# A change to a kernel

A Trainium2 kernel in Tile for eight cores. Each change is traced through the code before it is run; then its result is given, and at the end why.

## The reference

~~~python
import numpy as np
import jax
import jax.numpy as jnp
def _softmax(x, axis=-1):
    return jax.nn.softmax(x, axis=axis)
def _gelu(x):
    return jax.nn.gelu(x, approximate=True)
def _silu(x):
    return jax.nn.silu(x)
def _sigmoid(x):
    return jax.nn.sigmoid(x)
def _layernorm(x, axis=-1, eps=1e-05):
    m = jnp.mean(x, axis=axis, keepdims=True)
    v = jnp.var(x, axis=axis, keepdims=True)
    return (x - m) / jnp.sqrt(v + eps)
def _scatter_add(tgt, idx, src, axis=0):
    return tgt.at[idx].add(src)
def _segment_sum(src, seg, n):
    return jax.ops.segment_sum(src, seg, n)
kernel_name = 'mk_adj_preln_d2_adj_r2_d24bcc'
def setup_float32(seed: int=0):
    np.random.seed(seed)
    _w = jnp.asarray
    def _rec_inputs():
        import jax
        import jax.numpy as jnp
        _gk = jax.random.key(0)
        x = -0.000929 + 1 * jax.random.normal(jax.random.fold_in(_gk, 1), (8192, 64), jnp.float32)
        _a = jax.random.bernoulli(jax.random.fold_in(_gk, 2), 0.000976562, (8192, 8192))
        _a = jnp.logical_or(_a, jnp.eye(8192, dtype=bool))
        _af = _a.astype(jnp.float32)
        _af = _af * jax.random.uniform(jax.random.fold_in(_gk, 3), (8192, 8192), jnp.float32, 0.05, 1)
        adj = _af
        return (x, adj)
    x, adj = _rec_inputs()
    def _L0_gnn_setup():
        import jax, jax.numpy as jnp
        import numpy as np
        P_DROP = 0.1
        key = jax.random.key(0)
        k1, k2, k3 = jax.random.split(key, 3)
        N, D = (8192, 64)
        x = jax.random.normal(k1, (N, D), dtype=jnp.float32)
        adj = jax.random.uniform(k2, (N, N), dtype=jnp.float32)
        u = jax.random.uniform(k3, (N, D), dtype=jnp.float32)
        return {'x': x, 'adj': adj, 'u': u}
    _L0_gnn_all = _L0_gnn_setup()
    _L0_gnn_in = {k: v for k, v in _L0_gnn_all.items() if k in ('u',)}
    del _L0_gnn_all
    def _L1_gnn_setup():
        import jax, jax.numpy as jnp
        import numpy as np
        HOP = 2
        N = 8192
        HIDDEN = 64
        key = jax.random.key(0)
        k1, k2, k3 = jax.random.split(key, 3)
        user_embs = jax.random.normal(k1, (N, HIDDEN), dtype=jnp.float32)
        adj = jax.random.uniform(k2, (N, N), dtype=jnp.float32)
        limit = float(np.sqrt(6.0 / (2 * HIDDEN + HIDDEN)))
        W = jax.random.uniform(k3, (HOP, 2 * HIDDEN, HIDDEN), dtype=jnp.float32, minval=-limit, maxval=limit)
        return {'user_embs': user_embs, 'adj': adj, 'W': W}
    _L1_gnn_all = _L1_gnn_setup()
    _L1_gnn_in = {k: v for k, v in _L1_gnn_all.items() if k in ('W',)}
    del _L1_gnn_all
    return {'x': x, 'adj': adj, 'L0_gnn_u': _L0_gnn_in['u'], 'L1_gnn_W': _L1_gnn_in['W']}
def reference_float32(x, adj, L0_gnn_u, L1_gnn_W):
    import jax
    import jax.numpy as jnp
    def _L0_gnn_ref(x, adj, u):
        import jax, jax.numpy as jnp
        import numpy as np
        P_DROP = 0.1
        keep = (u >= P_DROP).astype(x.dtype)
        x_drop = x * keep / (1.0 - P_DROP)
        return jnp.matmul(adj, x_drop)
    def _L1_gnn_ref(user_embs, adj, W):
        import jax, jax.numpy as jnp
        import numpy as np
        HOP = 2
        N = 8192
        HIDDEN = 64
        x = user_embs
        for k in range(HOP):
            agg = adj @ x
            x = jnp.tanh(jnp.concatenate([agg, x], axis=1) @ W[k])
        return x
    h = jnp.maximum(_layernorm(x, axis=-1), 0.0)
    x = x + _L0_gnn_ref(h, adj, L0_gnn_u)
    h = jnp.maximum(_layernorm(x, axis=-1), 0.0)
    x = x + _L1_gnn_ref(h, adj, L1_gnn_W)
    return x
_drawn_inputs = setup_float32
def setup_float32(seed=0):
    import zlib
    import numpy as np
    out = dict(_drawn_inputs(seed))
    spreads = {}
    factors = {}
    for name, (base, spread) in spreads.items():
        noise = np.random.default_rng([zlib.crc32(name.encode()), seed]).standard_normal(out[name].shape)
        drawn = base * np.exp(spread * noise) if base else spread * noise
        out[name] = jnp.asarray(drawn.astype(out[name].dtype))
    for name, factor in factors.items():
        out[name] = (out[name] * factor).astype(out[name].dtype)
    return out
def setup_inputs():
    return {k: jnp.asarray(v).astype(jnp.bfloat16) for k, v in setup_float32(0).items()}
def reference(**inputs):
    out = reference_float32(**{k: v.astype(jnp.float32) for k, v in inputs.items()})
    return jax.tree.map(lambda v: v.astype(jnp.bfloat16), out)
~~~

## The kernel

This version passes the check below.

~~~python
import concourse.bass as bass
from concourse import mybir
from concourse.masks import make_identity
BF = mybir.dt.bfloat16
F32 = mybir.dt.float32
ALU = mybir.AluOpType
ACTF = mybir.ActivationFunctionType
AXX = mybir.AxisListType.X
EPS = 1e-05
NB = 8
def colbase(v):
    return 512 * (v % 2) + 128 * (v // 2)
def input_shard_spec():
    rows = (("core_a", "core_b", "hbm"), None)
    return {"x": rows, "adj": rows, "L0_gnn_u": rows}
def kernel(tc, ins, outs):
    nc = tc.nc
    x, adj, u, W = ins["x"], ins["adj"], ins["L0_gnn_u"], ins["L1_gnn_W"]
    out = outs[0]
    groups = [list(range(8))]
    adj_v = adj.rearrange("(g x v) (c a j) -> v g a x c j", v=NB, x=32, a=4, c=8)
    adj_c = adj.rearrange("(g x v) (c a j) -> v c a x g j", v=NB, x=32, a=4, c=8)
    with (
        tc.sbuf_pool(name="sb", bufs=1) as sb,
        tc.sbuf_pool(name="ld", bufs=5) as ld,
        tc.sbuf_pool(name="wk", bufs=2) as wk,
        tc.psum_pool(name="ps", bufs=1) as ps,
    ):
        xin = sb.tile([128, NB, 64], BF, name="xin")
        uin = sb.tile([128, NB, 64], BF, name="uin")
        eps = sb.tile([128, 1], F32, name="eps")
        mhalf = sb.tile([128, 1], F32, name="mhalf")
        warm = sb.tile([128, 1], F32, name="warm")
        wall = sb.tile([128, 4, 128], BF, name="wall")
        w1s = sb.tile([128, 64], BF, name="w1s")
        w1a, w1b, w2a, w2b = (wall[:, k, :] for k in range(4))
        ident = sb.tile([128, 128], BF, name="ident")
        aT = sb.tile([128, 32, 1024], F32, name="aT")
        aTb = aT[:].bitcast(BF).rearrange("p w (i q) -> p w i q", q=2)
        h0mine = sb.tile([128, NB, 64], BF, name="h0mine")
        h1mine = sb.tile([128, NB, 64], BF, name="h1mine")
        g2mine = sb.tile([128, NB, 64], BF, name="g2mine")
        fin = sb.tile([128, NB, 64], BF, name="fin")
        x1 = sb.tile([128, NB, 64], F32, name="x1")
        th = sb.tile([128, NB, 64], F32, name="th")
        h0 = sb.tile([128, 8, NB, 64], BF, name="h0")
        h1 = [sb.tile([128, 8, 64], BF, name=f"h1_{v}") for v in range(NB)]
        g2 = [sb.tile([128, 8, 2, 64], BF, name=f"g2_{k}") for k in range(4)]
        res = [sb.tile([128, 8, 4, 64], BF, name=f"res_{k}") for k in range(2)]
        h1T = sb.tile([128, 4, 128], BF, name="h1T")
        h2T = sb.tile([128, 4, 128], BF, name="h2T")
        shared = [h0[:]] + [t[:] for t in h1] + [t[:] for t in g2] + [t[:] for t in res]
        with tc.collective(replica_groups=groups, shared_outs=shared, sems=19) as cc, tc.manual_schedule():
            def gather(k, dst, src, acquire):
                inc = cc.remote_dma_broadcast_einops(dst, src, remote_sem=cc.sems[k], repeat="R p f -> S p R f")
                cc.wait_inc(cc.sems[k], inc, acquire=[acquire])
            def rows(v, g, nc_):
                t = ld.tile([128, 2048], BF, name="t")
                for a in range(4):
                    nc.sync.dma_start(
                        out=t[32 * a:32 * a + 32, :256 * nc_].rearrange("p (c j) -> p c j", c=nc_), in_=adj_v[v, g, a][:, :nc_]
                    )
                c0 = colbase(v) + 32 * g
                nc.vector.transpose(
                    out=aT[:, :4 * nc_, c0:c0 + 32].rearrange("p (c b) i -> p c b i", b=4),
                    in_=t[:, :256 * nc_].bitcast(F32).rearrange("p (c y b) -> p c b y", c=nc_, b=4),
                )
            def cols(v, c, t, eng, parts):
                for a in parts:
                    eng.dma_start(out=t[32 * a:32 * a + 32], in_=adj_c[v, c, a])
            def cols_early(v):
                us = [ld.tile([128, 4, 256], BF, name="u", bufs=2) for _ in range(2)]
                cols(v, 6, us[0], nc.gpsimd, range(4))
                cols(v, 7, us[1], nc.gpsimd, range(2))
                return us
            def flip(t, v, c):
                nc.vector.transpose(
                    out=aT[:, 4 * c:4 * c + 4, colbase(v):colbase(v) + 128].rearrange("p b (g x) -> p g b x", x=32),
                    in_=t[:].bitcast(F32).rearrange("p g (y b) -> p g b y", b=4),
                )
            nc.sync.dma_start(out=xin[:], in_=x.rearrange("(p v) d -> p v d", v=NB))
            nc.sync.dma_start(out=uin[:], in_=u.rearrange("(p v) d -> p v d", v=NB))
            nc.vector.memset(eps[:], EPS)
            nc.vector.memset(wall[:], 0.0)
            nc.vector.memset(mhalf[:], -0.5)
            nc.scalar.activation(out=warm[:], in_=eps[:], func=ACTF.Sqrt)
            s1 = sb.tile([128, NB], F32, name="s1")
            s2 = sb.tile([128, NB], F32, name="s2")
            xc, sq = x1, th
            keep = sb.tile([128, NB, 64], F32, name="keep")
            nc.vector.tensor_reduce(out=s1[:], in_=xin[:], axis=AXX, op=ALU.add)
            nc.vector.tensor_scalar(out=s1[:], in0=s1[:], scalar1=1.0 / 64, scalar2=None, op0=ALU.mult)
            nc.vector.tensor_tensor(out=xc[:], in0=xin[:], in1=s1[:].unsqueeze(2).broadcast_to([128, NB, 64]), op=ALU.subtract)
            nc.scalar.activation(out=sq[:], in_=xc[:], func=ACTF.Square)
            nc.vector.tensor_scalar(out=keep[:], in0=uin[:], scalar1=0.1, scalar2=1.0 / (1.0 - 0.1), op0=ALU.is_ge, op1=ALU.mult)
            nc.vector.tensor_reduce(out=s2[:], in_=sq[:], axis=AXX, op=ALU.add)
            nc.scalar.activation(out=s2[:], in_=s2[:], func=ACTF.Sqrt, bias=eps[:], scale=1.0 / 64)
            nc.vector.scalar_tensor_tensor(out=keep[:], in0=xc[:], scalar=0.0, in1=keep[:], op0=ALU.max, op1=ALU.mult)
            nc.vector.reciprocal(out=s2[:], in_=s2[:])
            nc.vector.tensor_tensor(out=h0mine[:], in0=keep[:], in1=s2[:].unsqueeze(2).broadcast_to([128, NB, 64]), op=ALU.mult)
            make_identity(nc, ident[:])
            gather(0, h0[:].rearrange("p c v d -> p c (v d)"), h0mine[:].rearrange("p v d -> p (v d)"), h0[:])
            agg = [[ps.tile([128, 256], F32, name=f"agg{k}{h}") for h in range(2)] for k in range(2)]
            agg_open = set()
            done = set()
            def hop1(vis, vj, last=False):
                for k in range(2):
                    for h in range(2):
                        vv = sorted(v // 2 for v in vis if v % 2 == k and v // 4 == h)
                        if not vv:
                            continue
                        lo, hi = vv[0], vv[-1] + 1
                        assert hi - lo == len(vv)
                        for c in range(8):
                            col = c % 2
                            nc.tensor.matmul(
                                agg[k][h][64 * col:64 * col + 64, 128 * (lo - 2 * h):128 * (hi - 2 * h)],
                                h1[vj][:, c, :], aTb[:, 4 * c + vj // 2, 512 * k + 128 * lo:512 * k + 128 * hi, vj % 2],
                                start=(k, h, col) not in agg_open, stop=last and c >= 6,
                                tile_position=(0, 64 * col), skip_group_check=True,
                            )
                            agg_open.add((k, h, col))
                for vi in vis:
                    assert (vi, vj) not in done
                    done.add((vi, vj))
            def hop1g(v, vj, g0, g1, cs=range(8)):
                k, h = v % 2, v // 4
                r0, r1 = colbase(v) + 32 * g0, colbase(v) + 32 * g1
                off = 512 * k + 256 * h
                for c in cs:
                    col = c % 2
                    nc.tensor.matmul(
                        agg[k][h][64 * col:64 * col + 64, r0 - off:r1 - off], h1[vj][:, c, :], aTb[:, 4 * c + vj // 2, r0:r1, vj % 2],
                        start=False, stop=False, tile_position=(0, 64 * col), skip_group_check=True,
                    )
            aggS = [[sb.tile([128, 256], BF, name=f"aggS{k}{h}") for h in range(2)] for k in range(2)]
            def close(h):
                nc.vector.tensor_copy(out=aggS[0][h][:], in_=agg[0][h][:])
                nc.scalar.copy(out=aggS[1][h][:], in_=agg[1][h][:])
            ys = {}
            def hop0(v, c):
                if c == 0:
                    ys[v] = ps.tile([128, 64], F32, name="y", bufs=2)
                    nc.tensor.matmul(ys[v][:], ident[:], xin[:, v, :], start=True, stop=False)
                for s in range(NB):
                    nc.tensor.matmul(
                        ys[v][:], aTb[:, 4 * c + s // 2, colbase(v):colbase(v) + 128, s % 2], h0[:, c, s, :],
                        start=False, stop=(c == 7 and s == 7),
                    )
            def norm(v):
                y = ys[v]
                st = wk.tile([128, 6], F32, name="st")
                mv = wk.tile([128, 2], F32, name="mv")
                sd = wk.tile([128, 1], F32, name="sd")
                z = wk.tile([128, 64], F32, name="z")
                nc.vector.bn_stats(out=st[:], in_=y[:])
                nc.vector.bn_aggr(out=mv[:], in_=st[:])
                nc.vector.tensor_scalar(out=z[:], in0=y[:], scalar1=mv[:, 0:1], scalar2=0.0, op0=ALU.subtract, op1=ALU.max)
                nc.gpsimd.tensor_scalar(out=sd[:], in0=mv[:, 1:2], scalar1=EPS, scalar2=None, op0=ALU.add)
                nc.gpsimd.tensor_tensor(out=sd[:], in0=sd[:], in1=mhalf[:], op=ALU.pow)
                nc.gpsimd.tensor_tensor(out=h1mine[:, v, :], in0=z[:], in1=sd[:].broadcast_to([128, 64]), op=ALU.mult)
                gather(1 + v, h1[v][:], h1mine[:, v, :], h1[v][:])
                nc.scalar.copy(out=x1[:, v, :], in_=y[:])
            nl = {}
            def norm_last(v, part):
                y = ys[v]
                if part == 0:
                    st = wk.tile([128, 6], F32, name="st")
                    mv = wk.tile([128, 2], F32, name="mv")
                    sd = wk.tile([128, 1], F32, name="sd")
                    nc.vector.bn_stats(out=st[:], in_=y[:])
                    nc.vector.bn_aggr(out=mv[:], in_=st[:])
                    nc.scalar.activation(out=sd[:], in_=mv[:, 1:2], func=ACTF.Sqrt, bias=eps[:])
                    nc.scalar.copy(out=x1[:, v, :], in_=y[:])
                    nl[v] = mv, sd
                else:
                    mv, sd = nl[v]
                    z = wk.tile([128, 64], F32, name="z")
                    nc.vector.tensor_scalar(out=z[:], in0=y[:], scalar1=mv[:, 0:1], scalar2=0.0, op0=ALU.subtract, op1=ALU.max)
                    nc.vector.reciprocal(out=sd[:], in_=sd[:])
                    nc.vector.tensor_scalar(out=h1mine[:, v, :], in0=z[:], scalar1=sd[:], scalar2=None, op0=ALU.mult)
                    gather(1 + v, h1[v][:], h1mine[:, v, :], h1[v][:])
            def halves(out, lhsT, rhs, **kw):
                for k in range(2):
                    m = slice(64 * k, 64 * k + 64)
                    nc.tensor.matmul(out[m], lhsT[:, m], rhs, tile_position=(0, 64 * k), skip_group_check=True, **kw)
            def full(out, lhsT, rhs, **kw):
                nc.tensor.matmul(out, lhsT, rhs, skip_group_check=True, **kw)
            def flip_h1(vv, eng):
                tp = ps.tile([128, 128], F32, name="y", bufs=2)
                halves(tp[:], h1mine[:, 2 * vv:2 * vv + 2, :].rearrange("p k d -> p (k d)"), ident[:], start=True, stop=True)
                eng(out=h1T[:, vv, :], in_=tp[:])
            def full(out, lhsT, rhs, **kw):
                nc.tensor.matmul(out, lhsT, rhs, skip_group_check=True, **kw)
            def flip_h1(vv, eng):
                tp = ps.tile([128, 128], BF, name="y", bufs=2)
                nc.tensor.transpose(tp[:], h1mine[:, 2 * vv:2 * vv + 2, :].rearrange("p k d -> p (k d)"), ident[:])
                eng(out=h1T[:, vv, :], in_=tp[:])
            for v in range(NB):
                split = v > 5
                if v == 7:
                    us = cols_early(7)
                for g in range(4):
                    rows(v, g, 6 if split else 8)
                    if 0 < v < 7 and g == 1:
                        norm(v - 1)
                    if v == 5 and g == 1:
                        us = cols_early(6)
                    if v == 7 and g == 0:
                        norm_last(6, 0)
                    if v == 7 and g == 1:
                        norm_last(6, 1)
                    if v == 6 and g == 1:
                        for vj in range(5):
                            hop1g(6, vj, 0, 2, range(6))
                if split:
                    u6, u7 = us
                    cols(v, 7, u7, nc.sync, range(2, 4))
                    flip(u6, v, 6)
                    flip(u7, v, 7)
                if v == 7:
                    Wv = W.rearrange("k (s r) d -> r (k s) d", s=2)
                    for k in range(2):
                        lo = slice(64 * k, 64 * k + 64)
                        nc.sync.dma_start(out=wall[lo, :, lo], in_=Wv)
                    for vj in range(6):
                        hop1g(7, vj, 0, 2, range(6))
                    hop1([0, 2], 6)
                    hop1([1], 6)
                for c in range(8):
                    hop0(v, c)
                if v % 2 == 0 and v > 0:
                    flip_h1(v // 2 - 1, nc.scalar.copy)
                if 0 < v < 6:
                    for vj in range(v - 1):
                        hop1([v], vj)
                    hop1(list(range(v + 1)), v - 1)
                if v == 6:
                    for vj in range(5):
                        hop1g(6, vj, 2, 4, range(6))
                        hop1g(6, vj, 0, 4, range(6, 8))
                        done.add((6, vj))
                    hop1([0], 5)
                    hop1([2], 5)
                    hop1([1, 3], 5)
                    hop1([4, 5, 6], 5)
            aggLS = sb.tile([128, 4, 128], BF, name="aggLS")
            pre = ps.tile([128, 4, 128], F32, name="pre")
            gp = ps.tile([128, 4, 128], F32, name="gp")
            def bulk(h):
                for k in range(2):
                    nc.tensor.matmul(pre[64 * k:64 * k + 64, 2 * h:2 * h + 2, :].rearrange("p v t -> p (v t)"), w1s[:], aggS[k][h][:],
                                     start=h == 0, stop=False, tile_position=(0, 64 * k), skip_group_check=True)
                halves(pre[:, 2 * h:2 * h + 2, :].rearrange("p v t -> p (v t)"), w1b,
                       h1T[:, 2 * h:2 * h + 2, :].rearrange("p v t -> p (v t)"), start=False, stop=False)
            als = {}
            def last(p, cs=range(8)):
                if 0 in cs:
                    als[p] = ps.tile([128, 128], F32, name="y", bufs=2)
                for c in cs:
                    for k in range(2):
                        nc.tensor.matmul(
                            als[p][64 * k:64 * k + 64, :], h1[7][:, c, :], aTb[:, 4 * c + 3, 512 * k + 128 * p:512 * k + 128 * p + 128, 1],
                            start=c == 0, stop=c == 7, tile_position=(0, 64 * k), skip_group_check=True,
                        )
                if 7 in cs:
                    (nc.scalar.copy if p == 1 else nc.vector.tensor_copy)(out=aggLS[:, p, :], in_=als[p][:])
            def hidden(p):
                mm = full if p == 3 else halves
                mm(pre[:, p, :], w1a, aggLS[:, p, :], start=False, stop=True)
                nc.scalar.activation(out=h2T[:, p, :], in_=pre[:, p, :], func=ACTF.Tanh)
            def spread(p):
                mm = full if p > 1 else halves
                mm(gp[:, p, :], h2T[:, p, :], w2a, start=True, stop=True)
                nc.vector.tensor_copy(out=g2mine[:, 2 * p:2 * p + 2, :].rearrange("p v d -> p (v d)"), in_=gp[:, p, :])
                if p == 0:
                    for q in range(2):
                        gather(9 + 9 * q, g2[0][:, :, q, :], g2mine[:, q, :], g2[0][:, :, q, :])
                    return
                gather(9 + p, g2[p][:].rearrange("p c v d -> p c (v d)"),
                       g2mine[:, 2 * p:2 * p + 2, :].rearrange("p v d -> p (v d)"), g2[p][:])
            for k in range(2):
                lo = slice(64 * k, 64 * k + 64)
                nc.scalar.copy(out=w1s[lo, :], in_=wall[lo, 0, lo])
            hop1([3], 6)
            norm_last(7, 0)
            norm_last(7, 1)
            close(0)
            nc.scalar.activation(out=warm[:], in_=eps[:], func=ACTF.Tanh)
            hop1([4, 5, 6], 6)
            for vj in range(5):
                hop1g(7, vj, 2, 4)
            bulk(0)
            hop1g(7, 5, 2, 4)
            flip_h1(3, nc.vector.tensor_copy)
            last(0)
            for vj in range(6):
                hop1g(7, vj, 0, 2, range(6, 8))
                done.add((7, vj))
            hop1([7], 6)
            hidden(0)
            last(1)
            spread(0)
            close(1)
            last(2)
            hidden(1)
            last(3)
            spread(1)
            bulk(1)
            hidden(2)
            o = [ps.tile([128, 2, 64], F32, name=f"agg{k}{h}") for h in range(2) for k in range(2)]
            o6 = ps.tile([128, 2, 64], F32, name="y", bufs=2)
            oat = [o[v // 2][:, v % 2, :] for v in range(NB)]
            oat[6] = o6[:, 0, :]
            def hop2w(vv):
                nc.tensor.matmul(o[vv][:].rearrange("p k d -> p (k d)"), h2T[:, vv, :], w2b, start=True, stop=False, skip_group_check=True)
                if vv == 3:
                    nc.tensor.matmul(oat[6], h2T[:, vv, :], w2b[:, 0:64], start=True, stop=False, skip_group_check=True)
            def hop2(v, piece, last):
                for q in range(2):
                    for c in range(8):
                        nc.tensor.matmul(
                            oat[v], aTb[:, 4 * c + piece, colbase(v):colbase(v) + 128, q], g2[piece][:, c, q, :],
                            start=False, stop=last and c == 7 and q == 1, skip_group_check=True,
                        )
            def finish(v0, n, sem):
                sl = slice(v0, v0 + n)
                oo = o[v0 // 2][:] if n == 2 else oat[v0].unsqueeze(1)
                nc.scalar.activation(out=th[:, sl, :], in_=oo, func=ACTF.Tanh)
                nc.vector.tensor_tensor(out=fin[:, sl, :], in0=th[:, sl, :], in1=x1[:, sl, :], op=ALU.add)
                dst = res[v0 // 4][:, :, v0 % 4:v0 % 4 + n, :]
                gather(sem, dst.rearrange("p c v d -> p c (v d)"), fin[:, sl, :].rearrange("p v d -> p (v d)"), dst)
            ov = out.rearrange("(c p h w) d -> h p c (w d)", c=8, h=2, w=4)
            for v in range(NB):
                if v % 2 == 0:
                    hop2w(v // 2)
                hop2(v, 0, False)
                if v == 0:
                    hidden(3)
                    spread(2)
                if v == 1:
                    spread(3)
            for v in range(NB):
                for piece in range(1, 4):
                    hop2(v, piece, piece == 3)
                if v in (1, 3, 5):
                    finish(v - 1, 2, 13 + v // 2)
                if v > 5:
                    finish(v, 1, 16 + v - 6)
                if v in (3, 7):
                    nc.sync.dma_start(out=ov[v // 4], in_=res[v // 4][:].rearrange("p c w d -> p c (w d)"))
~~~

## The check

Each version is built for the chip and then run in the instruction-level simulator with its race detector on. The run must end, and the outputs must be finite and agree with the reference within bounds. A version can fail by a data race, a semaphore race, a deadlock, NaN or inf, wrong values, a read of memory that it has not written, or a refusal by the build. The simulator fills memory that was never written with NaN and refuses most reads of bytes that still belong to an earlier tile. Tile gives a tile its slot at its first write; tiles of one tag take their slots in the order in which the code first writes them, while other ready work may be reordered; a deadlock over slots is found when the kernel is built.

## Change 1, to the kernel above

~~~diff
--- before.py
+++ after.py
@@ -50,10 +50,14 @@
         h1T = sb.tile([128, 4, 128], BF, name="h1T")
         h2T = sb.tile([128, 4, 128], BF, name="h2T")
         shared = [h0[:]] + [t[:] for t in h1] + [t[:] for t in g2] + [t[:] for t in res]
-        with tc.collective(replica_groups=groups, shared_outs=shared, sems=19) as cc, tc.manual_schedule():
+        with tc.collective(replica_groups=groups, shared_outs=shared, sems=16) as cc, tc.manual_schedule():
             def gather(k, dst, src, acquire):
                 inc = cc.remote_dma_broadcast_einops(dst, src, remote_sem=cc.sems[k], repeat="R p f -> S p R f")
-                cc.wait_inc(cc.sems[k], inc, acquire=[acquire])
+                if acquire is not None:
+                    cc.wait_inc(cc.sems[k], owed.pop(k, 0) + inc, acquire=[acquire])
+                else:
+                    owed[k] = owed.get(k, 0) + inc
+            owed = {}
             def rows(v, g, nc_):
                 t = ld.tile([128, 2048], BF, name="t")
                 for a in range(4):
@@ -138,6 +142,10 @@
                 nc.vector.tensor_copy(out=aggS[0][h][:], in_=agg[0][h][:])
                 nc.scalar.copy(out=aggS[1][h][:], in_=agg[1][h][:])
             ys = {}
+            def keep_warm(n):
+                d = ps.tile([128, 512], F32, name="gp")
+                for _ in range(n):
+                    nc.tensor.matmul(d[:], ident[:], h0[:, 0, :, :].rearrange("p s d -> p (s d)"), start=True, stop=True)
             def hop0(v, c):
                 if c == 0:
                     ys[v] = ps.tile([128, 64], F32, name="y", bufs=2)
@@ -171,7 +179,6 @@
                     nc.vector.bn_stats(out=st[:], in_=y[:])
                     nc.vector.bn_aggr(out=mv[:], in_=st[:])
                     nc.scalar.activation(out=sd[:], in_=mv[:, 1:2], func=ACTF.Sqrt, bias=eps[:])
-                    nc.scalar.copy(out=x1[:, v, :], in_=y[:])
                     nl[v] = mv, sd
                 else:
                     mv, sd = nl[v]
@@ -180,6 +187,7 @@
                     nc.vector.reciprocal(out=sd[:], in_=sd[:])
                     nc.vector.tensor_scalar(out=h1mine[:, v, :], in0=z[:], scalar1=sd[:], scalar2=None, op0=ALU.mult)
                     gather(1 + v, h1[v][:], h1mine[:, v, :], h1[v][:])
+                    nc.scalar.copy(out=x1[:, v, :], in_=y[:])
             def halves(out, lhsT, rhs, **kw):
                 for k in range(2):
                     m = slice(64 * k, 64 * k + 64)
@@ -202,14 +210,20 @@
                     us = cols_early(7)
                 for g in range(4):
                     rows(v, g, 6 if split else 8)
-                    if 0 < v < 7 and g == 1:
+                    if 0 < v < 5 and g == 1:
                         norm(v - 1)
+                    if v in (5, 6) and g < 2:
+                        norm_last(v - 1, g)
                     if v == 5 and g == 1:
                         us = cols_early(6)
                     if v == 7 and g == 0:
                         norm_last(6, 0)
                     if v == 7 and g == 1:
                         norm_last(6, 1)
+                        Wv = W.rearrange("k (s r) d -> r (k s) d", s=2)
+                        for k in range(2):
+                            lo = slice(64 * k, 64 * k + 64)
+                            nc.gpsimd.dma_start(out=wall[lo, :, lo], in_=Wv)
                     if v == 6 and g == 1:
                         for vj in range(5):
                             hop1g(6, vj, 0, 2, range(6))
@@ -219,10 +233,6 @@
                     flip(u6, v, 6)
                     flip(u7, v, 7)
                 if v == 7:
-                    Wv = W.rearrange("k (s r) d -> r (k s) d", s=2)
-                    for k in range(2):
-                        lo = slice(64 * k, 64 * k + 64)
-                        nc.sync.dma_start(out=wall[lo, :, lo], in_=Wv)
                     for vj in range(6):
                         hop1g(7, vj, 0, 2, range(6))
                     hop1([0, 2], 6)
@@ -232,16 +242,16 @@
                 if v % 2 == 0 and v > 0:
                     flip_h1(v // 2 - 1, nc.scalar.copy)
                 if 0 < v < 6:
-                    for vj in range(v - 1):
+                    for vj in range(v if v == 5 else v - 1):
                         hop1([v], vj)
-                    hop1(list(range(v + 1)), v - 1)
+                    if v < 5:
+                        hop1(list(range(v + 1)), v - 1)
                 if v == 6:
                     for vj in range(5):
                         hop1g(6, vj, 2, 4, range(6))
                         hop1g(6, vj, 0, 4, range(6, 8))
                         done.add((6, vj))
                     hop1([0], 5)
-                    hop1([2], 5)
                     hop1([1, 3], 5)
                     hop1([4, 5, 6], 5)
             aggLS = sb.tile([128, 4, 128], BF, name="aggLS")
@@ -275,7 +285,7 @@
                 nc.vector.tensor_copy(out=g2mine[:, 2 * p:2 * p + 2, :].rearrange("p v d -> p (v d)"), in_=gp[:, p, :])
                 if p == 0:
                     for q in range(2):
-                        gather(9 + 9 * q, g2[0][:, :, q, :], g2mine[:, q, :], g2[0][:, :, q, :])
+                        gather((9, 15)[q], g2[0][:, :, q, :], g2mine[:, q, :], g2[0][:, :, q, :])
                     return
                 gather(9 + p, g2[p][:].rearrange("p c v d -> p c (v d)"),
                        g2mine[:, 2 * p:2 * p + 2, :].rearrange("p v d -> p (v d)"), g2[p][:])
@@ -323,13 +333,14 @@
                             oat[v], aTb[:, 4 * c + piece, colbase(v):colbase(v) + 128, q], g2[piece][:, c, q, :],
                             start=False, stop=last and c == 7 and q == 1, skip_group_check=True,
                         )
-            def finish(v0, n, sem):
+            def finish(v0, n):
                 sl = slice(v0, v0 + n)
                 oo = o[v0 // 2][:] if n == 2 else oat[v0].unsqueeze(1)
                 nc.scalar.activation(out=th[:, sl, :], in_=oo, func=ACTF.Tanh)
                 nc.vector.tensor_tensor(out=fin[:, sl, :], in0=th[:, sl, :], in1=x1[:, sl, :], op=ALU.add)
                 dst = res[v0 // 4][:, :, v0 % 4:v0 % 4 + n, :]
-                gather(sem, dst.rearrange("p c v d -> p c (v d)"), fin[:, sl, :].rearrange("p v d -> p (v d)"), dst)
+                gather(13 + v0 // 4, dst.rearrange("p c v d -> p c (v d)"), fin[:, sl, :].rearrange("p v d -> p (v d)"),
+                       res[v0 // 4][:] if v0 + n in (4, 8) else None)
             ov = out.rearrange("(c p h w) d -> h p c (w d)", c=8, h=2, w=4)
             for v in range(NB):
                 if v % 2 == 0:
@@ -344,8 +355,8 @@
                 for piece in range(1, 4):
                     hop2(v, piece, piece == 3)
                 if v in (1, 3, 5):
-                    finish(v - 1, 2, 13 + v // 2)
+                    finish(v - 1, 2)
                 if v > 5:
-                    finish(v, 1, 16 + v - 6)
+                    finish(v, 1)
                 if v in (3, 7):
                     nc.sync.dma_start(out=ov[v // 4], in_=res[v // 4][:].rearrange("p c w d -> p c (w d)"))
~~~

### Trace

1. Hunks in order.
 - Collective: `sems=19` becomes 16. `gather` accepts `acquire=None`, storing its increment in `owed` instead of waiting.
 - `keep_warm(n)`: a helper with a PSUM tile of tag `gp` and matmuls from `h0`.
 - `norm_last`: the copy `x1[:, v, :]` from `y` moves from part 0 to the end of part 1.
 - Row loop: `norm(v - 1)` only for v 1 to 4; `norm_last(v - 1, g)` for v 5 and 6. The load of `wall` moves to v == 7, g == 1, on gpsimd.
 - The old load on sync is removed.
 - hop1 schedule: at v == 5 the loop runs over `range(5)`; `hop1(list(range(v + 1)), v - 1)` runs only for v < 5; `hop1([2], 5)` is removed.
 - `spread(0)`: semaphores 9 and 15 instead of 9 and 18.
 - `finish`: semaphore 13 + v0 // 4, with a wait only when v0 + n is 4 or 8; its calls lose the semaphore argument.

2. Do the semaphore indices fit in 16? `gather(0)`, `gather(1 + v)` gives 1 to 8, `spread(0)` gives 9 and 15, `spread(1..3)` gives 10, 11, 12, and `finish` gives 13 and 14. That is 0 to 15, each index used by one purpose. The count closes.

3. Can the shared semaphores 13 and 14 release a wait early? `finish(0, 2)`: 0 + 2 = 2, so `None` and `owed[13] = inc`. `finish(2, 2)`: 4, so the wait is for `owed.pop(13, 0) + inc`, both broadcasts. `finish(4, 2)` and `finish(6, 1)` (sum 7) go to `owed[14]`; `finish(7, 1)` waits for all three increments. The Trainium skill's DMA page warns that two DMAs sharing a semaphore make intermediate values meaningless. Here no intermediate value is awaited, only the full sum, and each sender contributes only those broadcasts. The acquire is all of `res[v0 // 4][:]`, which covers every `dst`. The stores at v == 3 and v == 7 follow these waits. This closes.

4. Is `owed` defined before it is used? `owed = {}` follows the `def` but precedes `gather(0, ...)`. With `owed` empty, `owed.pop(k, 0) + inc` equals the old wait. Closed.

5. `keep_warm` has no call in the printed code, so its tile `gp` never takes a slot and adds no PSUM.

6. Does moving the `x1` copy starve the `y` slots? Tag order: y0, y1, y2, tp0, y3, y4, tp1, y5, y6, tp2, y7, tp3, als0 and so on, with two slots. y5 takes tp1's slot and y6 takes y4's: `norm_last(4, 0)` and `(4, 1)` are traced at v == 5, g 0 and 1, before `hop0(6)`. tp2 needs y5's slot, freed at v == 6, g == 1. y7 takes tp2's slot, and tp3 the slot that y6 held, freed at v == 7, g == 1. als0 takes y7's slot, and `norm_last(7, 1)` comes before `last(0)`. The copy waits only on y, not on PE work placed later. No cycle is seen.

7. Are the `norm_last` operands for v 4 and 5 legal? The Sqrt activation reads `mv` with `bias=eps[:]`, as for v 6. `reciprocal`, then `tensor_scalar` with `scalar1=sd[:]`, write `h1mine[:, v, :]` before the gather. `st`, `mv`, `sd`, `z` have two slots of tag order v by v, and `nl[v]` is consumed one g later. The value is the same 1/sqrt(var + eps). Closed.

8. Is `wall` written before its readers? `memset(wall, 0)` is at the start; the gpsimd DMAs fill `wall[lo, :, lo]` at v == 7, g == 1; `w1s` copies and `bulk` come after the loop. The source and destination are both bf16, so no cast. `Wv` is not used elsewhere. The gpsimd DMAs sit after `cols_early(7)`, whose slots are freed by the v == 6 `flip`s on Vector, traced earlier. Closed.

9. hop1 coverage: `agg` must receive every pair (vi, vj) with vj 0 to 6, while `last` supplies vj = 7. Trace of the new loop:
 - v = 1: `hop1([0,1], 0)`. v = 2: (2,0), then [0,1,2] with 1. v = 3: (3,0), (3,1), then [0..3] with 2. v = 4: (4,0..2), then [0..4] with 3.
 - v = 5: `range(5)` gives (5,0) to (5,4); `if v < 5` is false, so `hop1([0..5], 4)` is not issued.
 - v = 6: `hop1g(6, vj...)` for vj 0 to 4; then [0], [1,3], [4,5,6] with 5.
 - v = 7 and tail: [0,2], [1], [3], [4,5,6], [7] with 6, and `hop1g(7, ...)` for vj 0 to 5 in both halves.

10. Question: where do (0,4), (1,4), (2,4), (3,4), (4,4) and (2,5) come from? In the old code the first five came from `hop1(list(range(6)), 4)` and the last from `hop1([2], 5)`. In the new code vj = 4 is met only with vi = 5 (v == 5), 6 and 7 (`hop1g`). No added line holds them, and the hunk offsets stay at 10 from that hunk to the next, so nothing was inserted between. `done` is only used to refuse duplicates (`assert (vi, vj) not in done`); no assertion asks for completeness, so the build says nothing.

11. Are the banks still opened properly? `(k, h, col) not in agg_open` gives start at v = 1 for h = 0, v = 4 for (0,1), v = 5 by `hop1([5], 0)` for (1,1). Their columns get later overwrites or adds. Every column is written by some product, so no unwritten PSUM and no NaN. `close(0)` and `close(1)` read finite sums.

12. How large is the loss? Column class 4 is an eighth of the nodes. About 8192 × 0.000977 ≈ 8 random neighbours per row, so rows of classes 0 to 3 lose about one neighbour on average. Class 2 loses about two with (2,5). Class 4 also loses its diagonal term, since (4,4) contains adj[i, i], weight 0.05 to 1. An h1 entry is a relu of a normalised row, of order 0.5 to 1. With W of spread about 0.1 over 64 inputs, the tanh argument moves by some tenths in five of eight row classes. The second hop then sums those altered values over neighbours into all rows. Errors in the output are of the order of 0.1 beside values of a few units, well beyond bf16 rounding. The bounds of the check are not given, so only a loose bound would hide it.

13. Weighing. Semaphore sharing, slot order, `wall` and `norm_last` all close. The missing six block products are certain on every schedule, silent at build and finite at run. The forecast is finite but wrong outputs; the only doubt is how loose the bound is.

Verdict before the run: it gives wrong values (chance of passing: 6 in 100).

### Result

The version gave wrong values.

~~~text
AssertionError: relative error 4.780193e-02 > 2e-2
assert 0.047801932272681244 < 0.02
~~~

## Trying a fix

Step 10 names the fault: the products (0,4) to (4,4) and (2,5) never reach `agg`. Those missing sums explain the relative error 4.780193e-02, above the bound 2e-2. Column 4 needs `hop1` over `range(5)` at v == 5, and column 5 needs row block 2.

~~~diff
--- before.py
+++ after.py
@@ -245,6 +245,5 @@
                     for vj in range(v if v == 5 else v - 1):
                         hop1([v], vj)
-                    if v < 5:
-                        hop1(list(range(v + 1)), v - 1)
+                    hop1(list(range(min(v + 1, 5))), v - 1)
                 if v == 6:
                     for vj in range(5):
@@ -252,5 +251,5 @@
                         hop1g(6, vj, 0, 4, range(6, 8))
                         done.add((6, vj))
-                    hop1([0], 5)
+                    hop1([0, 2], 5)
                     hop1([1, 3], 5)
                     hop1([4, 5, 6], 5)
~~~

Every pair with vj 0 to 6 is now issued once: at v == 5 `range(5)` leaves (5,4) to the loop, so the assertion on `done` holds. Rows 0 and 2 are adjacent columns of `agg[0][0]`, whose groups are already open. No tile, slot or semaphore is added. The remaining risk is a smaller numerical fault hidden by the lost products, which seems unlikely. Chance of passing: 93 in 100.

The patched version passed the check.

The pass confirms that the six products were the whole failure; it was not run on a chip. The patch cures the fault and adds no ordering. It puts back the products of both removed calls, (2,5) and (0,4) to (4,4), while (5,4) stays in the loop at v == 5, and it keeps the other hunks. "Column 4 needs `hop1` over `range(5)` at v == 5" is too narrow: the adds could also come later, before `close`. `keep_warm` still has no call.

## Why change 1 failed

The product needs every block, which the code's own structure dictates: 8 × 7 = 56 pairs in `agg`, of which the failing version issued 50. Before the change only its hand-written list of calls kept them complete, since `assert (vi, vj) not in done` refuses repeats and nothing counts the pairs. A chip would compute the same incomplete sums (not run there).

The trace in hindsight. Correct, and for the real cause. Steps 9 and 10 decided it by listing the issued pairs and finding the six that are absent. Step 12 estimated, without the bounds, an output error of order 0.1 beside values of a few units, which is a few hundredths in relative terms; the run reported a relative error of 4.780193e-02, above the bound 2e-2, and so settled the one doubt of step 13. Its finite values agree with step 11. The patched version leaves the lines of steps 2 to 8 as they were, and it passed.

To carry over. When a change reorders, splits or removes blocked accumulation calls, list every (row block, column block) pair before and after and compare with the full product, because a guard that refuses only repeats lets a dropped block through silently.
